# A change to a kernel

A Trainium2 kernel in raw Bass. Each change is traced through the code before it is run; then its result is given, and at the end why.

## The inputs

From the reference program:

~~~python
kernel_name = 'mk_perceiver_d1_seqx_r8_4521a3'
~~~

The reference program's inputs, by name, type and shape:

~~~text
x: float32 [1, 128, 512]
ctx_4096: float32 [1, 2048, 512]
L0_xattn_Wq: float32 [512, 4096]
L0_xattn_Wk: float32 [512, 1024]
L0_xattn_Wv: float32 [512, 1024]
L0_xattn_Wo: float32 [4096, 512]
L0_xattn_q_norm_w: float32 [128]
L0_xattn_k_norm_w: float32 [128]
L0_attn_in_proj_w: float32 [10304, 512]
L0_attn_conv_weight: float32 [6144, 4]
L0_attn_conv_bias: float32 [6144]
L0_attn_dt_bias: float32 [64]
L0_attn_A_log: float32 [64]
L0_attn_D: float32 [64]
L0_attn_norm_weight: float32 [4096]
L0_attn_out_proj_w: float32 [512, 4096]
L0_ffn_weight: float32 [512, 512]
L0_ffn_bias: float32 [512]
L0_ffn_lora_A: float32 [3, 16, 512]
L0_ffn_lora_B: float32 [3, 512, 16]
L0_ffn_lora_start_indices: int32 [4]
~~~

## The kernel

This version passes the check below. Parts that the changes do not touch are left out, as marked.

~~~python
from contextlib import ExitStack
import numpy as np
import concourse.bass as bass
from concourse import mybir
F32 = mybir.dt.float32
F32R = mybir.dt.float32r
I32 = mybir.dt.int32
ALU = mybir.AluOpType
ACT = mybir.ActivationFunctionType
AX = mybir.AxisListType
P = 128
Q = 128
CTX = 2048
KV = CTX + Q
DM = 512
DC = DM // P
HD = 128
HEADS, GROUPS = 32, 8
HPG = HEADS // GROUPS
TILES = KV // P
CHUNK = 512
CHUNKS = CTX // CHUNK
PARTS = CHUNKS + 1
SCORE_BANKS = 7
KT_BATCH = 4
KT_BATCHES = -(-TILES // KT_BATCH)
KN_SLOTS = 2 * KT_BATCH
RMS_EPS = 1e-6
MH, MP, MN, MG = 64, 64, 128, 8
MI = MH * MP
GW = MI // MG
GH = MH // MG
CONV = MI + 2 * MG * MN
TAPS = 4
XBC_TILES = CONV // P
X_TILES = MI // P
BLK = 512
XBC_BLKS, GATE_BLKS = CONV // BLK, MI // BLK
TPB = BLK // P
LN_EPS = 1e-5
ADAPTERS, RANK = 3, 16
AR = ADAPTERS * RANK
def perceiver_program(nc, x, ctx_t, wq, wkv, wo, q_norm, k_norm, w_xbc, w_gate, w_dt, conv_w, conv_b,
                      dt_bias, a_log, d_skip, norm_w, w_out, ffn_w, ffn_b, lora_a, lora_b, starts, picks, out):
    st = ExitStack()
    with st:
        def sem(name):
            return st.enter_context(nc.semaphore(name))
        def sb(name, shape, dt=F32):
            return st.enter_context(nc.sbuf_tensor(name, shape, dt))
# ... lines 51 to 59 left out
        bank = [st.enter_context(nc.psum_tensor(f"bank{n}", [P, 512], F32)) for n in range(8)]
        at = ExitStack()
        def asb(name, shape, dt=F32):
            return at.enter_context(nc.sbuf_tensor(name, shape, dt))
# ... lines 64 to 112 left out
        after = sb("after", [P, P])
# ... lines 114 to 141 left out
        small_in = sem("small_in")
        ctx_in = [sem(f"ctx_in{n}") for n in range(CHUNKS)]
        wkv_in = sem("wkv_in")
        wx_in = sem("wx_in")
# ... lines 146 to 160 left out
        last_scores = sem("last_scores")
        scores = sem("scores")
        part_max_ok = sem("part_max_ok")
        max_ok = sem("max_ok")
# ... lines 165 to 175 left out
        qt_hi_ok = sem("qt_hi_ok")
        qt_lo_ok = sem("qt_lo_ok")
        kv_done = sem("kv_done")
        k_ms_ok = sem("k_ms_ok")
        k_rs_ok = sem("k_rs_ok")
        kn_ok = sem("kn_ok")
        v_hi_ok = sem("v_hi_ok")
        v_lo_ok = sem("v_lo_ok")
        k_tp = sem("k_tp")
        kt_hi_ok = sem("kt_hi_ok")
# ... lines 186 to 189 left out
        pv_done = sem("pv_done")
        o_hi_ok = sem("o_hi_ok")
        o_lo_ok = sem("o_lo_ok")
        wo_done = sem("wo_done")
        res_ok = sem("res_ok")
        dve_step = sem("dve_step")
        pool_step = sem("pool_step")
# ... lines 197 to 202 left out
        dt_done = sem("dt_done")
        blk_done = sem("blk_done")
        tap0_ok = sem("tap0_ok")
        taps_ok = sem("taps_ok")
        conv_ok = sem("conv_ok")
        x_tp = sem("x_tp")
        xs_ok = sem("xs_ok")
        gate_ok = sem("gate_ok")
        gatew_ok = sem("gatew_ok")
        sp_act = sem("sp_act")
        sp_dve = sem("sp_dve")
        dt_ok = sem("dt_ok")
        cb_done = sem("cb_done")
        gm_ok = sem("gm_ok")
        seg_ok = sem("seg_ok")
        seg_done = sem("seg_done")
        dec_ok = sem("dec_ok")
        mix_ok = sem("mix_ok")
        dtx_ok = sem("dtx_ok")
        xd_ok = sem("xd_ok")
        y_done = sem("y_done")
        y_ok = sem("y_ok")
        g_ms_ok = sem("g_ms_ok")
        g_rs_ok = sem("g_rs_ok")
        yn_ok = sem("yn_ok")
        y_tp = sem("y_tp")
        yt_ok = sem("yt_ok")
        op_done = sem("op_done")
        la_done = sem("la_done")
        lt_ok = sem("lt_ok")
        ffn_done = sem("ffn_done")
        fin_ok = sem("fin_ok")
        out_done = sem("out_done")
        LOOPED = GROUPS - 2
        SMALL2, FFN_LOADS = 7, 6
        N_BLKS = XBC_BLKS + GATE_BLKS
        W_OUT_AT = N_BLKS % 8
        N_SC = HPG * CHUNKS
        N_EX = HPG * PARTS
        PIECE = 512
        block = st.enter_context(nc.Block())
        q_bank, out_bank, key_bank = bank[2], bank[6], bank[7]
        def exp_bank(j):
            return bank[j % 2]
        def kv_bank(j):
            return bank[3 + j % 3]
        def wo_bank(h):
            return bank[5 + h % 2]
        def exps_before(n):
            return n // CHUNKS * PARTS + n % CHUNKS + 1
        def batch_tiles(b):
            return range(KT_BATCH * b, min(KT_BATCH * b + KT_BATCH, TILES))
        @block.sync
        def _(sp):
            sp.dma_start(res[:, :], x).then_inc(x_in, 16)
            sp.dma_start(wkv_raw[:, :, :], wkv[0]).then_inc(wkv_in, 16)
            for n in range(CHUNKS):
                sp.dma_start(probs[:, :, n * CHUNK:(n + 1) * CHUNK], ctx_t[:, :, n * CHUNK:(n + 1) * CHUNK])\
                    .then_inc(ctx_in[n], 16)
                if n == 0:
                    sp.dma_start(wx_raw[:, :, :], wq[0]).then_inc(wx_in, 16)
                    sp.dma_start(qkw[:, 0:1], q_norm).then_inc(small_in, 16)
                    sp.dma_start(qkw[:, 1:2], k_norm).then_inc(small_in, 16)
            sp.wait_ge(wq_ok, 1)
            sp.dma_start(wx_raw[:, :, :], wq[1]).then_inc(wx_in, 16)
            def load(dst, src, g, done):
                src = src[g] if isinstance(g, int) else src[bass.ds(g, 1)].rearrange("g p c n -> p (g c) n")
                sp.dma_start(dst[:, :, :], src).then_inc(done, 16)
            def group(i, more, more_q):
                if more:
                    sp.wait_ge(wkv_ok, i + 1)
                    load(wkv_raw, wkv, i + 1, wkv_in)
                    sp.wait_ge(wq_ok, i + 2)
                else:
                    sp.wait_ge(wo_ok, i)
                load(wx_raw, wo, i, wx_in)
                if more_q:
                    sp.wait_ge(wo_ok, i + 1)
                    load(wx_raw, wq, i + 2, wx_in)
            with sp.Fori(0, LOOPED) as i:
                group(i, True, True)
            group(LOOPED, True, False)
            group(LOOPED + 1, False, False)
            sp.wait_ge(kv_done, TILES * GROUPS)
            w_blocks = [w_xbc[n] for n in range(XBC_BLKS)] + [w_gate[n] for n in range(GATE_BLKS)]
            for n in range(8):
                sp.dma_start(w_in[n][:, :, :], w_blocks[n]).then_inc(w_in_in[n], 16)
            sp.wait_ge(res_ok, HPG * GROUPS + 1)
            for dst, src in ((wdt[:, :, :], w_dt), (cw[:, :, :], conv_w), (cb[:, :], conv_b),
                             (dtb[:, :], dt_bias.broadcast_to([P, MH])), (alog[:, :], a_log.broadcast_to([P, MH])),
                             (dskip[:, :], d_skip.broadcast_to([P, MH]))):
                sp.dma_start(dst, src).then_inc(small2_in, 16)
            sp.dma_start(gate[:, :], norm_w.broadcast_to([P, MI])).then_inc(small2_in, 16)
            for dst, src in ((lw[:, :, :], ffn_w), (la[:, :, :], lora_a), (lb[:, :], lora_b),
                             (lbias[:, :], ffn_b.broadcast_to([P, DM])), (lst[:, :], starts.broadcast_to([AR, 4])),
# ... lines 298 to 309 left out
        def _(pool):
            steps = [0]
            def link(ins):
                steps[0] += 1
                ins.then_inc(pool_step, 1)
                pool.wait_ge(pool_step, steps[0])
# ... lines 316 to 323 left out
            def layernorm_root(n):
                pool.wait_ge(ln_var, n)
                nc.gpsimd.tensor_tensor(rstd[:, :], mv[:, 1:2], neghalf[:, 0:1], ALU.pow).then_inc(ln_rs, 1)
            def flat(t):
                return t[:, :, :].rearrange("p c n -> p (c n)")
            def split_wkv(p):
                pool.wait_ge(wkv_in, p * 16 + 16)
                pool.wait_ge(kv_done, p * TILES)
                r, h, l = flat(wkv_raw), flat(wkv_hi), flat(wkv_lo)
                nc.gpsimd.tensor_tensor(h, r, zero1[:, 0:1].broadcast_to([P, DC * 2 * HD]), ALU.add).then_inc(wkv_hi_ok, 1)
                pool.wait_ge(wkv_hi_ok, p + 1)
                nc.gpsimd.tensor_tensor(l, r, h, ALU.subtract).then_inc(wkv_ok, 1)
            def lo_quarter(hi_ok, count, k, hi, lo, done):
                pool.wait_ge(hi_ok, count + (k + 1))
                part = nc.gpsimd.tensor_tensor(lo[:, k, :], wx_raw[:, k, :], hi[:, k, :], ALU.subtract)
                if k == 3:
                    part.then_inc(done, 1)
            def key_root(p, j):
                pool.wait_ge(k_ms_ok, p * TILES + (j + 1))
                nc.gpsimd.tensor_tensor(k_rs[:, j:j + 1], k_ms[:, j:j + 1], rms_eps[:, 0:1], ALU.add).then_inc(k_rs_ok, 1)
                pool.wait_ge(k_rs_ok, p * (2 * TILES) + (2 * j + 1))
                nc.gpsimd.tensor_tensor(k_rs[:, j:j + 1], k_rs[:, j:j + 1], neghalf[:, 0:1], ALU.pow).then_inc(k_rs_ok, 1)
            def query_root(p):
                pool.wait_ge(q_ms_ok, p + 1)
                nc.gpsimd.tensor_tensor(q_rs[:, :], q_ms[:, :], inv_hd[:, :], ALU.mult).then_inc(q_rs_ok, 1)
                pool.wait_ge(q_rs_ok, p * 3 + 1)
                nc.gpsimd.tensor_tensor(q_rs[:, :], q_rs[:, :], rms_eps[:, :], ALU.add).then_inc(q_rs_ok, 1)
                pool.wait_ge(q_rs_ok, p * 3 + 2)
                nc.gpsimd.tensor_tensor(q_rs[:, :], q_rs[:, :], neghalf[:, 0:HPG], ALU.pow).then_inc(q_rs_ok, 1)
# ... lines 353 to 355 left out
            for j in range(TILES):
# ... lines 357 to 359 left out
                if j >= 13:
                    lo_quarter(wq_hi_ok, 4, j - 13, wq_hi, wq_lo, wq_ok)
            def group(i, more, more_q):
                if more:
                    split_wkv(i + 1)
                for j in range(TILES):
                    if more:
                        key_root(i + 1, j)
                        if j == 2:
                            query_root(i + 1)
                    if j in (3, 5, 7, 9):
                        lo_quarter(wo_hi_ok, i * 4, (j - 3) // 2, wo_hi, wo_lo, wo_ok)
                    if j in (10, 12, 14, 16) and more_q:
                        lo_quarter(wq_hi_ok, i * 4 + 8, (j - 10) // 2, wq_hi, wq_lo, wq_ok)
            with pool.Fori(0, LOOPED) as i:
                group(i, True, True)
            group(LOOPED, True, False)
            group(LOOPED + 1, False, False)
            pool.wait_ge(res_ok, HPG * GROUPS + 1)
            link(nc.gpsimd.memset(after[:, :], 1.0))
            link(nc.gpsimd.memset(upto[:, :], 1.0))
# ... lines 381 to 409 left out
        def _(act):
            def hi_part(dst, src, done):
                nc.scalar.activation(dst, src, ACT.Copy).then_inc(done, 1)
            def key_squares(p, j):
                act.wait_ge(kv_done, p * TILES + (j + 1))
                if not (isinstance(p, int) and j == 0):
                    act.wait_ge(k_ms_ok, p * TILES + j)
                nc.scalar.activation(junk[:, :], kv_bank(j)[:, 0:HD], ACT.Square, scale=HD ** -0.5,
                                     accum_out=k_ms[:, j:j + 1]).then_inc(k_ms_ok, 1)
            def values_hi(j):
                hi_part(v_hi[:, j, :], kv_bank(j)[:, HD:2 * HD], v_hi_ok)
            def keys_hi(p, b):
                t = batch_tiles(b)
                act.wait_ge(k_tp, p * KT_BATCHES + (b + 1))
                hi_part(kt_hi[:, t.start * P:t.stop * P], key_bank[:, 0:len(t) * P], kt_hi_ok)
            def queries_raw(p):
                act.wait_ge(q_done, p + 1)
                nc.scalar.activation(q_raw[:, :, :].rearrange("p h d -> p (h d)"), q_bank[:, :], ACT.Copy)\
                    .then_inc(q_raw_ok, 1)
            def queries_hi(p):
                act.wait_ge(qt_ok, p + 1)
                hi_part(qt_hi[:, :], q_tmp[:, :, :].rearrange("p h d -> p (h d)"), qt_hi_ok)
            def exps_hi(i, j):
                act.wait_ge(p_tp, i * TILES + (j + 1))
                if j >= 2:
                    act.wait_ge(pv_done, i * TILES + (j - 1))
                hi_part(pt_hi[j % 2][:, :], exp_bank(j)[:, :], pt_hi_ok)
            def hi_quarter(k, hi, done):
                hi_part(hi[:, k, :], wx_raw[:, k, :], done)
            act.wait_ge(ctx_in[0], 16)
            hi_part(kv_hi[:, :, 0:CHUNK], probs[:, :, 0:CHUNK], ctx_hi_ok)
            act.wait_ge(ln_tp, 1)
            hi_part(kv_hi[:, :, CTX:KV], bank[0][:, :].rearrange("p (c n) -> p c n", c=DC), xt_hi_ok)
            act.wait_ge(wx_in, 16)
            for k in range(4):
                hi_quarter(k, wq_hi, wq_hi_ok)
            for n in range(1, CHUNKS):
                act.wait_ge(ctx_in[n], 16)
                hi_part(kv_hi[:, :, n * CHUNK:(n + 1) * CHUNK], probs[:, :, n * CHUNK:(n + 1) * CHUNK], ctx_hi_ok)
            for j in range(TILES):
                key_squares(0, j)
                values_hi(j)
                if j == 4:
                    queries_raw(0)
                if j >= 6 and (j - 6) % KT_BATCH == 0:
                    keys_hi(0, (j - 6) // KT_BATCH)
                if j == 14:
                    queries_hi(0)
                if 10 <= j < 14:
                    if j == 10:
                        act.wait_ge(wx_in, 32)
                    hi_quarter(j - 10, wq_hi, wq_hi_ok)
            keys_hi(0, 3)
            keys_hi(0, 4)
            def group(i, more, more_q):
                for h in range(HPG):
                    act.wait_ge(max_ok, i * HPG + (h + 1))
                    for c in range(PARTS):
                        if c < CHUNKS:
                            src, dst = bank[(CHUNKS * h + c) % SCORE_BANKS][:, :], probs[:, h, c * CHUNK:(c + 1) * CHUNK]
                        else:
                            src, dst = key_bank[:, h * P:(h + 1) * P], probs[:, h, CTX:KV]
                        nc.scalar.activation(dst, src, ACT.Exp, bias=neg_max[:, h:h + 1],
                                             accum_out=part_sum[:, h, c:c + 1]).then_inc(exp_ok, 1)
                if more:
                    queries_raw(i + 1)
                exps_hi(i, 0)
                if more:
                    key_squares(i + 1, 0)
                for j in range(TILES):
                    if j + 1 < TILES:
                        exps_hi(i, j + 1)
                        if more and j + 2 < TILES:
                            key_squares(i + 1, j + 1)
                    act.wait_ge(pv_done, i * TILES + (j + 1))
                    if j + 1 == TILES:
                        hi_part(o_hi[:, :], out_bank[:, :], o_hi_ok)
                    if more:
                        values_hi(j)
                        if j + 2 == TILES:
                            key_squares(i + 1, j + 1)
                        if j == 7:
                            queries_hi(i + 1)
                        if j in (5, 9, 13, 15):
                            keys_hi(i + 1, 3 if j == 15 else (j - 5) // KT_BATCH)
                    if 1 <= j <= 4:
                        if j == 1:
                            act.wait_ge(wx_in, i * 32 + (48 if more else 32))
                            act.wait_ge(wo_done, i * HPG + 1)
                        hi_quarter(j - 1, wo_hi, wo_hi_ok)
                    if more_q and 10 <= j <= 13:
                        if j == 10:
                            act.wait_ge(wx_in, i * 32 + 64)
                            act.wait_ge(q_done, i + 2)
                        hi_quarter(j - 10, wq_hi, wq_hi_ok)
                if more:
                    keys_hi(i + 1, 4)
            with act.Fori(0, LOOPED) as i:
                group(i, True, True)
            group(LOOPED, True, False)
            group(LOOPED + 1, False, False)
            act.wait_ge(ln_tp, 2)
            nc.scalar.activation(xnt[:, :, :].rearrange("p c n -> p (c n)"), bank[0][:, :], ACT.Copy).then_inc(xnt_ok, 1)
            act.wait_ge(small2_in, 16 * SMALL2)
            nc.scalar.activation(neg_a[:, :], alog[:, :], ACT.Exp).then_inc(sp_act, 1)
            act.wait_ge(sp_dve, 2)
            nc.scalar.activation(sp_t[:, 2, :], sp_t[:, 1, :], ACT.Exp).then_inc(sp_act, 1)
            act.wait_ge(sp_dve, 3)
            nc.scalar.activation(sp_t[:, 4, :], sp_t[:, 3, :], ACT.Ln).then_inc(sp_act, 1)
            def last_tap(n):
                act.wait_ge(blk_done, n + 1)
                if n >= 2:
                    act.wait_ge(conv_ok, n - 1)
                for t in range(TPB):
                    k = TPB * n + t
                    last = nc.scalar.activation(cacc[n % 2][:, t, :], bank[2 + n % 2][:, t * P:(t + 1) * P], ACT.Identity,
                                                scale=cw[:, k, TAPS - 1:TAPS], bias=cb[:, k:k + 1])
                last.then_inc(tap0_ok, 1)
            def conv_silu(n):
                act.wait_ge(taps_ok, n + 1)
                if n < GATE_BLKS:
                    if n >= 2:
                        act.wait_ge(x_tp, n - 1)
                    dst = xc_t[n % 2][:, :, :]
                else:
                    dst = bc_t[:, TPB * (n - GATE_BLKS):TPB * (n - GATE_BLKS + 1), :]
                nc.scalar.activation(dst, cacc[n % 2][:, :, :], ACT.Silu).then_inc(conv_ok, 1)
            def x_back(n):
                act.wait_ge(x_tp, n + 1)
                nc.scalar.activation(xs[:, n * BLK:(n + 1) * BLK], bank[4 + n % 2][:, :], ACT.Copy).then_inc(xs_ok, 1)
# ... lines 540 to 551 left out
            for g in range(MG + 3):
                if g < MG:
                    for half in range(2):
                        act.wait_ge(seg_done, 2 * g + half + 1)
                        if g >= 2 and half == 0:
                            act.wait_ge(y_done, g - 1)
                        nc.scalar.activation(dec[g % 2][:, 4 * half:4 * half + 4, :].rearrange("p h n -> p (h n)"),
# ... lines 559 to 574 left out
        def _(dve):
            steps = [0]
            def link(ins):
                steps[0] += 1
                ins.then_inc(dve_step, 1)
                dve.wait_ge(dve_step, steps[0])
            def lo_part(dst, src, hi, done):
                nc.vector.tensor_tensor(dst, src, hi, ALU.subtract).then_inc(done, 1)
            def layernorm(n):
                link(nc.vector.bn_stats(stats[:, :], res[:, :]))
                link(nc.vector.bn_aggr(mv[:, :], stats[:, :]))
                nc.vector.tensor_scalar(mv[:, 1:2], mv[:, 1:2], LN_EPS, None, ALU.add).then_inc(ln_var, 1)
                dve.wait_ge(ln_rs, n)
                nc.vector.tensor_scalar(xn[:, :], res[:, :], mv[:, 0:1], rstd[:, 0:1], ALU.subtract, ALU.mult)\
                    .then_inc(ln_out, 1)
            def keys_normed(p, j):
                dve.wait_ge(k_rs_ok, p * (2 * TILES) + (2 * j + 2))
                if j >= KN_SLOTS:
                    dve.wait_ge(k_tp, p * KT_BATCHES + (j // KT_BATCH - 1))
                nc.vector.tensor_scalar(kn[:, j % KN_SLOTS, :], kv_bank(j)[:, 0:HD], k_rs[:, j:j + 1], None, ALU.mult)\
                    .then_inc(kn_ok, 1)
            def values_lo(p, j):
                dve.wait_ge(v_hi_ok, p * TILES + (j + 1))
                lo_part(v_lo[:, j, :], kv_bank(j)[:, HD:2 * HD], v_hi[:, j, :], v_lo_ok)
            def keys_lo(p, b):
                t = batch_tiles(b)
                s = slice(t.start * P, t.stop * P)
                dve.wait_ge(kt_hi_ok, p * KT_BATCHES + (b + 1))
                lo_part(kt_lo[:, s], key_bank[:, 0:len(t) * P], kt_hi[:, s], kt_lo_ok)
            def queries_squares(p):
                dve.wait_ge(q_raw_ok, p + 1)
                nc.vector.tensor_tensor(q_tmp[:, :, :], q_raw[:, :, :], q_raw[:, :, :], ALU.mult).then_inc(q_sq_ok, 1)
                dve.wait_ge(q_sq_ok, p + 1)
                nc.vector.tensor_reduce(q_ms[:, :], q_tmp[:, :, :], AX.X, ALU.add).then_inc(q_ms_ok, 1)
            def queries_normed(p):
                dve.wait_ge(q_rs_ok, p * 3 + 3)
                nc.vector.tensor_tensor(q_tmp[:, :, :], q_raw[:, :, :], q_rs[:, :].unsqueeze(2).broadcast_to([P, HPG, HD]),
                                        ALU.mult).then_inc(qn_ok, 1)
            def queries_weighted(p):
                dve.wait_ge(q_tp, p + 1)
                nc.vector.tensor_scalar(q_tmp[:, :, :].rearrange("p h d -> p (h d)"), q_bank[:, :], qkw[:, 2:3], None,
                                        ALU.mult).then_inc(qt_ok, 1)
            def queries_lo(p):
                dve.wait_ge(qt_hi_ok, p + 1)
                lo_part(qt_lo[:, :], q_tmp[:, :, :].rearrange("p h d -> p (h d)"), qt_hi[:, :], qt_lo_ok)
            def exps_lo(i, j):
                dve.wait_ge(pt_hi_ok, i * TILES + (j + 1))
                lo_part(pt_lo[j % 2][:, :], exp_bank(j)[:, :], pt_hi[j % 2][:, :], pt_lo_ok)
            dve.sem_inc(res_ok, 1)
            dve.wait_ge(x_in, 16)
            dve.wait_ge(const_ok, 5)
            layernorm(1)
            dve.wait_ge(small_in, 32)
            link(nc.vector.tensor_scalar(qkw[:, 2:3], qkw[:, 0:1], qkw[:, 1:2], float(HD) ** -0.5, ALU.mult, ALU.mult))
            dve.wait_ge(wkv_in, 16)
            nc.vector.tensor_copy(wkv_hi[:, :, :], wkv_raw[:, :, :]).then_inc(wkv_hi_ok, 1)
            dve.wait_ge(wkv_hi_ok, 1)
            lo_part(wkv_lo[:, :, :], wkv_raw[:, :, :], wkv_hi[:, :, :], wkv_ok)
            for n in range(CHUNKS):
                s = slice(n * CHUNK, (n + 1) * CHUNK)
                dve.wait_ge(ctx_hi_ok, n + 1)
                lo_part(kv_lo[:, :, s], probs[:, :, s], kv_hi[:, :, s], ctx_lo_ok)
                if n == 0:
                    dve.wait_ge(xt_hi_ok, 1)
                    lo_part(kv_lo[:, :, CTX:KV], bank[0][:, :].rearrange("p (c n) -> p c n", c=DC), kv_hi[:, :, CTX:KV],
                            xt_lo_ok)
            for j in range(TILES):
                values_lo(0, j)
                if j == 5:
                    queries_squares(0)
                if j >= 1:
                    keys_normed(0, j - 1)
                if j >= 6 and (j - 6) % KT_BATCH == 0:
                    keys_lo(0, (j - 6) // KT_BATCH)
                if j == 11:
                    queries_normed(0)
                if j == 13:
                    queries_weighted(0)
                if j == 15:
                    queries_lo(0)
            keys_normed(0, TILES - 1)
            keys_lo(0, 3)
            keys_lo(0, 4)
            def chunk_maximum(i, n):
                dve.wait_ge(scores, i * N_SC + (n + 1))
                nc.vector.tensor_reduce(part_max[:, n // CHUNKS, n % CHUNKS:n % CHUNKS + 1], bank[n % SCORE_BANKS][:, :],
                                        AX.X, ALU.max).then_inc(part_max_ok, 1)
            def latents_maxima(i):
                dve.wait_ge(last_scores, i + 1)
                nc.vector.tensor_reduce(part_max[:, :, CHUNKS], key_bank[:, :].rearrange("p (h n) -> p h n", h=HPG),
                                        AX.X, ALU.max).then_inc(part_max_ok, 1)
            def head_maximum(i, h):
                dve.wait_ge(part_max_ok, i * (N_SC + 1) + (CHUNKS * (h + 1) + 1))
                nc.vector.tensor_reduce(neg_max[:, h:h + 1], part_max[:, h, :], AX.X, ALU.max, negate=True)\
                    .then_inc(max_ok, 1)
            for c in range(CHUNKS):
                chunk_maximum(0, c)
            latents_maxima(0)
            head_maximum(0, 0)
            def group(i, more):
                for h in range(1, HPG):
                    for c in range(CHUNKS):
                        chunk_maximum(i, CHUNKS * h + c)
                    head_maximum(i, h)
                exps_lo(i, 0)
                for j in range(TILES):
                    if j + 1 < TILES:
                        exps_lo(i, j + 1)
                    if j == 2:
                        dve.wait_ge(exp_ok, i * N_EX + N_EX)
                        nc.vector.tensor_reduce(row_sum[:, :], part_sum[:, :, :], AX.X, ALU.add).then_inc(sum_ok, 1)
                        dve.wait_ge(sum_ok, i + 1)
                        nc.vector.reciprocal(inv_sum[:, :], row_sum[:, :]).then_inc(inv_ok, 1)
                    if j + 1 == TILES:
                        dve.wait_ge(o_hi_ok, i + 1)
                        lo_part(o_lo[:, :], out_bank[:, :], o_hi[:, :], o_lo_ok)
                    if more:
                        values_lo(i + 1, j)
                        keys_normed(i + 1, j)
                        if j == 1:
                            queries_squares(i + 1)
                        if j == 3:
                            queries_normed(i + 1)
                        if j == 6:
                            queries_weighted(i + 1)
                        if j == 8:
                            queries_lo(i + 1)
                        if j in (5, 9, 13, 15):
                            keys_lo(i + 1, 3 if j == 15 else (j - 5) // KT_BATCH)
                if more:
                    chunk_maximum(i + 1, 0)
                    keys_lo(i + 1, 4)
                    for c in range(1, CHUNKS):
                        chunk_maximum(i + 1, c)
                    latents_maxima(i + 1)
                    head_maximum(i + 1, 0)
                for h in range(HPG):
                    dve.wait_ge(wo_done, i * HPG + (h + 2))
                    dve.wait_ge(res_ok, i * HPG + (h + 1))
                    if h == 0:
                        dve.wait_ge(inv_ok, i + 1)
                    nc.vector.scalar_tensor_tensor(out=res[:, :], in0=wo_bank(h)[:, :], scalar=inv_sum[:, h:h + 1],
                                                   in1=res[:, :], op0=ALU.mult, op1=ALU.add).then_inc(res_ok, 1)
            with dve.Fori(0, LOOPED) as i:
                group(i, True)
            group(LOOPED, True)
            group(LOOPED + 1, False)
            dve.wait_ge(res_ok, HPG * GROUPS + 1)
            layernorm(2)
            dve.wait_ge(small2_in, 16 * SMALL2)
            dve.wait_ge(dt_done, 1)
            X, NA, E, U, L, T = (sp_t[:, k, :] for k in range(6))
            nc.vector.tensor_tensor(X, bank[1][:, 0:MH], dtb[:, :], ALU.add).then_inc(sp_dve, 1)
            dve.wait_ge(sp_dve, 1)
            nc.vector.scalar_tensor_tensor(out=NA, in0=X, scalar=-1.0, in1=X, op0=ALU.mult, op1=ALU.min).then_inc(sp_dve, 1)
            dve.wait_ge(sp_act, 2)
            nc.vector.tensor_scalar(U, E, 1.0, None, ALU.add).then_inc(sp_dve, 1)
            dve.wait_ge(sp_dve, 3)
            link(nc.vector.tensor_scalar(T, U, -1.0, None, ALU.add))
            link(nc.vector.tensor_scalar(NA, T, 0.0, None, ALU.is_equal))
            link(nc.vector.tensor_tensor(T, T, NA, ALU.add))
            link(nc.vector.reciprocal(T, T))
            link(nc.vector.tensor_tensor(T, T, E, ALU.mult))
            dve.wait_ge(sp_act, 3)
            link(nc.vector.tensor_tensor(T, T, L, ALU.mult))
            link(nc.vector.tensor_tensor(NA, NA, E, ALU.mult))
            link(nc.vector.tensor_tensor(T, T, NA, ALU.add))
            nc.vector.scalar_tensor_tensor(out=dt[:, :], in0=X, scalar=zero1[:, 0:1], in1=T, op0=ALU.max, op1=ALU.add)\
                .then_inc(dt_ok, 1)
            dve.wait_ge(dt_ok, 1)
            nc.vector.scalar_tensor_tensor(out=a_dt[:, :], in0=dt[:, :], scalar=-1.0, in1=neg_a[:, :],
                                           op0=ALU.mult, op1=ALU.mult).then_inc(dt_ok, 1)
            for n in range(XBC_BLKS):
                dve.wait_ge(tap0_ok, n + 1)
                for back in range(1, TAPS):
                    for t in range(TPB):
                        k = TPB * n + t
                        last = nc.vector.scalar_tensor_tensor(
                            out=cacc[n % 2][:, t, back:Q], in0=bank[2 + n % 2][:, t * P:(t + 1) * P - back],
                            scalar=cw[:, k, TAPS - 1 - back:TAPS - back], in1=cacc[n % 2][:, t, back:Q],
                            op0=ALU.mult, op1=ALU.add)
# ... lines 756 to 764 left out
            def segments(g):
                if g >= 2:
                    dve.wait_ge(seg_done, 2 * (g - 1))
                nc.vector.tensor_tensor(seg[g % 2][:, :, :], a_dt[:, g * GH:(g + 1) * GH].unsqueeze(2).broadcast_to([P, GH, P]),
                                        after[:, :].unsqueeze(1).broadcast_to([P, GH, P]), ALU.mult).then_inc(seg_ok, 1)
# ... lines 770 to 808 left out
        def _(pe):
            def split_product(dst, a_hi, a_lo, b_hi, b_lo, start, stop):
                nc.tensor.matmul(dst, a_hi, b_hi, start=start, stop=False)
                nc.tensor.matmul(dst, a_hi, b_lo, start=False, stop=False)
                return nc.tensor.matmul(dst, a_lo, b_hi, start=False, stop=stop)
            def rows_transposed(n):
                pe.wait_ge(ln_out, n)
                for c in range(DC):
                    last = nc.tensor.transpose(bank[0][:, c * P:(c + 1) * P], xn[:, c * P:(c + 1) * P], ident[:, :])
                last.then_inc(ln_tp, 1)
            def queries():
                for c in range(DC):
                    last = split_product(q_bank[:, :], kv_hi[:, c, CTX:KV], kv_lo[:, c, CTX:KV], wq_hi[:, c, :], wq_lo[:, c, :],
                                         c == 0, c == DC - 1)
                last.then_inc(q_done, 1)
            def queries_transposed(p):
                pe.wait_ge(qn_ok, p + 1)
                for h in range(HPG):
                    last = nc.tensor.transpose(q_bank[:, h * P:(h + 1) * P], q_tmp[:, h, :], ident[:, :])
                last.then_inc(q_tp, 1)
            def keys_values(p, j):
                if j >= 3:
                    pe.wait_ge(v_lo_ok, p * TILES + (j - 2))
                    pe.wait_ge(kn_ok, p * TILES + (j - 2))
                t = slice(j * P, (j + 1) * P)
                for c in range(DC):
                    last = split_product(kv_bank(j)[:, 0:2 * HD], kv_hi[:, c, t], kv_lo[:, c, t], wkv_hi[:, c, :], wkv_lo[:, c, :],
                                         c == 0, c == DC - 1)
                last.then_inc(kv_done, 1)
            def keys_transposed(p, b):
                t = batch_tiles(b)
                pe.wait_ge(kn_ok, p * TILES + t.stop)
                if b >= 1:
                    pe.wait_ge(kt_lo_ok, p * KT_BATCHES + b)
                for k, j in enumerate(t):
                    last = nc.tensor.transpose(key_bank[:, k * P:(k + 1) * P], kn[:, j % KN_SLOTS, :], ident[:, :])
                last.then_inc(k_tp, 1)
            pe.sem_inc(wo_done, 1)
            pe.wait_ge(const_ok, 5)
            rows_transposed(1)
            for j in range(TILES):
                if j == 0:
                    pe.wait_ge(wkv_ok, 1)
                if j < CTX // P and j % (CHUNK // P) == 0:
                    pe.wait_ge(ctx_lo_ok, j // (CHUNK // P) + 1)
                if j == TILES - 1:
                    pe.wait_ge(xt_lo_ok, 1)
                if j == 4:
                    pe.wait_ge(wq_ok, 1)
                    pe.wait_ge(xt_lo_ok, 1)
                    queries()
                if j == 13:
                    queries_transposed(0)
                keys_values(0, j)
                if j >= 6 and (j - 6) % KT_BATCH == 0:
                    keys_transposed(0, (j - 6) // KT_BATCH)
            keys_transposed(0, 3)
            keys_transposed(0, 4)
            def chunk_scores(i, n):
                h, c = n // CHUNKS, n % CHUNKS
                s, k = slice(h * P, (h + 1) * P), slice(c * CHUNK, (c + 1) * CHUNK)
                split_product(bank[n % SCORE_BANKS][:, :], qt_hi[:, s], qt_lo[:, s], kt_hi[:, k], kt_lo[:, k], True, True)\
                    .then_inc(scores, 1)
            def latents_scores(p):
                pe.wait_ge(kt_lo_ok, p * KT_BATCHES + KT_BATCHES)
                for h in range(HPG):
                    s = slice(h * P, (h + 1) * P)
                    last = split_product(key_bank[:, s], qt_hi[:, s], qt_lo[:, s], kt_hi[:, CTX:KV], kt_lo[:, CTX:KV], True, True)
                last.then_inc(last_scores, 1)
            pe.wait_ge(qt_lo_ok, 1)
            pe.wait_ge(kt_lo_ok, CHUNKS)
            pe.wait_ge(v_lo_ok, TILES - 1)
            for c in range(CHUNKS):
                chunk_scores(0, c)
            latents_scores(0)
            def group(i, more):
                def exps_transposed(j):
                    if j == 0:
                        pe.wait_ge(exp_ok, i * N_EX + exps_before(14))
                    elif j == 1:
                        pe.wait_ge(exp_ok, i * N_EX + exps_before(15))
                    elif j == 2:
                        pe.wait_ge(exp_ok, i * N_EX + N_EX)
                    if j >= 2:
                        pe.wait_ge(pt_lo_ok, i * TILES + (j - 1))
                    for h in range(HPG):
                        last = nc.tensor.transpose(exp_bank(j)[:, h * P:(h + 1) * P], probs[:, h, j * P:(j + 1) * P],
                                                   ident[:, :])
                    last.then_inc(p_tp, 1)
                for n in range(CHUNKS, N_SC):
                    if n == 4:
                        pe.wait_ge(v_lo_ok, i * TILES + TILES)
                        pe.wait_ge(kn_ok, i * TILES + TILES)
                    elif n == 5:
                        pe.wait_ge(res_ok, i * HPG + 1)
                    elif n >= SCORE_BANKS:
                        pe.wait_ge(exp_ok, i * N_EX + exps_before(n - SCORE_BANKS))
                    chunk_scores(i, n)
                if more:
                    pe.wait_ge(wq_ok, i + 2)
                    pe.wait_ge(exp_ok, i * N_EX + exps_before(9))
                    queries()
                    pe.wait_ge(wkv_ok, i + 2)
                    pe.wait_ge(exp_ok, i * N_EX + exps_before(10))
                    keys_values(i + 1, 0)
                    pe.wait_ge(exp_ok, i * N_EX + exps_before(11))
                    keys_values(i + 1, 1)
                exps_transposed(0)
                exps_transposed(1)
                for j in range(TILES):
                    if 1 <= j < TILES - 1:
                        exps_transposed(j + 1)
                    if more and j in (5, 9, 13):
                        keys_transposed(i + 1, (j - 5) // KT_BATCH)
                    if more and j == 5:
                        queries_transposed(i + 1)
                    pe.wait_ge(pt_lo_ok, i * TILES + (j + 1))
                    split_product(out_bank[:, :], v_hi[:, j, :], v_lo[:, j, :], pt_hi[j % 2][:, :], pt_lo[j % 2][:, :],
                                  j == 0, j == TILES - 1).then_inc(pv_done, 1)
                    if more and j + 2 < TILES - 1:
                        keys_values(i + 1, j + 2)
                    if more and j + 2 == TILES:
                        keys_values(i + 1, j + 1)
                        keys_transposed(i + 1, 3)
                if more:
                    pe.wait_ge(qt_lo_ok, i + 2)
                    for c in range(CHUNKS):
                        if c == 3:
                            keys_transposed(i + 1, 4)
                            pe.wait_ge(v_lo_ok, i * TILES + (2 * TILES - 1))
                            pe.wait_ge(kn_ok, i * TILES + (2 * TILES - 1))
                        chunk_scores(i + 1, c)
                    latents_scores(i + 1)
                pe.wait_ge(wo_ok, i + 1)
                pe.wait_ge(o_lo_ok, i + 1)
                for h in range(HPG):
                    s = slice(h * P, (h + 1) * P)
                    if h >= 2:
                        pe.wait_ge(res_ok, i * HPG + h)
                    split_product(wo_bank(h)[:, :], o_hi[:, s], o_lo[:, s], wo_hi[:, h, :], wo_lo[:, h, :], True, True)\
                        .then_inc(wo_done, 1)
            with pe.Fori(0, LOOPED) as i:
                group(i, True)
            group(LOOPED, True)
            group(LOOPED + 1, False)
            def product(dst, lhs, rhs):
                for c in range(DC):
                    last = nc.tensor.matmul(dst, lhs(c), rhs(c), start=c == 0, stop=c == DC - 1)
                return last
            rows_transposed(2)
            pe.wait_ge(xnt_ok, 1)
            pe.wait_ge(small2_in, 16 * SMALL2)
            product(bank[1][:, 0:MH], lambda c: xnt[:, c, :], lambda c: wdt[:, c, :]).then_inc(dt_done, 1)
            def x_transposed(n):
                pe.wait_ge(conv_ok, n + 1)
                if n >= 2:
                    pe.wait_ge(xs_ok, n - 1)
                for t in range(TPB):
                    last = nc.tensor.transpose(bank[4 + n % 2][:, t * P:(t + 1) * P], xc_t[n % 2][:, t, :], ident[:, :])
                last.then_inc(x_tp, 1)
            for n in range(XBC_BLKS + GATE_BLKS):
                pe.wait_ge(w_in_in[n % 8], 16 * (n // 8 + 1))
                w = w_in[n % 8]
                if n < XBC_BLKS:
                    if n >= 2:
                        pe.wait_ge(taps_ok, n - 1)
                    for t in range(TPB):
                        s = slice(t * P, (t + 1) * P)
                        last = product(bank[2 + n % 2][:, s], lambda c: w[:, c, s], lambda c: xnt[:, c, :])
                    last.then_inc(blk_done, 1)
                else:
                    if n < XBC_BLKS + 2:
                        pe.wait_ge(taps_ok, n - 1)
                    else:
                        pe.wait_ge(gate_ok, n - 1 - XBC_BLKS)
                    product(bank[2 + n % 2][:, :], lambda c: xnt[:, c, :], lambda c: w[:, c, :]).then_inc(blk_done, 1)
                if 2 <= n < X_TILES // TPB + 2:
                    x_transposed(n - 2)
            for g in range(MG + 3):
                if g < MG:
                    if g >= 1:
                        pe.wait_ge(gm_ok, g)
                    else:
                        pe.wait_ge(conv_ok, XBC_BLKS)
                        pe.wait_ge(const_ok, 6)
                    nc.tensor.matmul(bank[6][:, 0:P], bc_t[:, g, :], bc_t[:, MG + g, :], start=True, stop=True).then_inc(cb_done, 1)
# ... lines 995 to 1025 left out
                if g >= 3:
# ... lines 1027 to 1029 left out
                    for t in range(TPB):
                        last = nc.tensor.matmul(bank[7][:, :], yt[k % 2][:, t, :], w_in[(W_OUT_AT + k) % 8][:, t, :],
                                                start=k == 0 and t == 0, stop=k == MG - 1 and t == TPB - 1)
                    last.then_inc(op_done, 1)
            rows_transposed(3)
# ... lines 1035 to 1041 left out
def kernel(**inputs):
    from concourse import bacc
    from concourse.bass_utils import run_bass_kernel_spmd
    def a(name):
        return np.asarray(inputs[name])
    def chunks(m):
        return np.ascontiguousarray(m.reshape(-1, P, m.shape[1]).transpose(1, 0, 2))
    def column_blocks(m, width):
        return np.ascontiguousarray(m.reshape(m.shape[0] // P, P, -1, width).transpose(2, 1, 0, 3))
    wk, wv = (column_blocks(a(f"L0_xattn_{n}"), HD) for n in ("Wk", "Wv"))
    w_in = a("L0_attn_in_proj_w").T
# ... lines 1053 to 1079 left out
    for name, v in arrays.items():
        given[f"in_{name}"] = np.ascontiguousarray(v)
        args.append(nc.dram_tensor(f"in_{name}", v.shape, mybir.dt.from_np(v.dtype), kind="ExternalInput").ap())
    args.append(nc.dram_tensor("layer_out", (Q, DM), F32, kind="ExternalOutput").ap())
    perceiver_program(nc, *args)
    r = run_bass_kernel_spmd(nc, [given], core_ids=[0])
    return r.results[0]["layer_out"].reshape(1, Q, DM)
~~~

## The check

Each version is built for the chip and then run in the instruction-level simulator with its race detector on. The run must end, and the outputs must be finite and agree with the reference within bounds. A version can fail by a data race, a semaphore race, a deadlock, NaN or inf, wrong values, a read of memory that it has not written, or a refusal by the build. The simulator fills memory that was never written with NaN and refuses most reads of bytes that still belong to an earlier tile.

## Change 1, to the kernel above

~~~diff
--- before.py
+++ after.py
@@ -247,7 +247,8 @@
         def kv_bank(j):
             return bank[3 + j % 3]
         def wo_bank(h):
-            return bank[5 + h % 2]
+            return bank[4 + (h + 1) % 3]
+        SCORE_ORDER = [1, 2, 0] + list(range(3, HPG * CHUNKS))
         def exps_before(n):
             return n // CHUNKS * PARTS + n % CHUNKS + 1
         def batch_tiles(b):
@@ -479,15 +480,13 @@
                 for j in range(TILES):
                     if j + 1 < TILES:
                         exps_hi(i, j + 1)
-                        if more and j + 2 < TILES:
+                        if more:
                             key_squares(i + 1, j + 1)
                     act.wait_ge(pv_done, i * TILES + (j + 1))
                     if j + 1 == TILES:
                         hi_part(o_hi[:, :], out_bank[:, :], o_hi_ok)
                     if more:
                         values_hi(j)
-                        if j + 2 == TILES:
-                            key_squares(i + 1, j + 1)
                         if j == 7:
                             queries_hi(i + 1)
                         if j in (5, 9, 13, 15):
@@ -656,7 +655,7 @@
             keys_lo(0, 3)
             keys_lo(0, 4)
             def chunk_maximum(i, n):
-                dve.wait_ge(scores, i * N_SC + (n + 1))
+                dve.wait_ge(scores, i * N_SC + (SCORE_ORDER.index(n) + 1))
                 nc.vector.tensor_reduce(part_max[:, n // CHUNKS, n % CHUNKS:n % CHUNKS + 1], bank[n % SCORE_BANKS][:, :],
                                         AX.X, ALU.max).then_inc(part_max_ok, 1)
             def latents_maxima(i):
@@ -667,8 +666,8 @@
                 dve.wait_ge(part_max_ok, i * (N_SC + 1) + (CHUNKS * (h + 1) + 1))
                 nc.vector.tensor_reduce(neg_max[:, h:h + 1], part_max[:, h, :], AX.X, ALU.max, negate=True)\
                     .then_inc(max_ok, 1)
-            for c in range(CHUNKS):
-                chunk_maximum(0, c)
+            for n in SCORE_ORDER[:CHUNKS]:
+                chunk_maximum(0, n)
             latents_maxima(0)
             head_maximum(0, 0)
             def group(i, more):
@@ -686,11 +685,18 @@
                         dve.wait_ge(sum_ok, i + 1)
                         nc.vector.reciprocal(inv_sum[:, :], row_sum[:, :]).then_inc(inv_ok, 1)
                     if j + 1 == TILES:
+                        if more:
+                            keys_normed(i + 1, j)
+                            for n in SCORE_ORDER[:2]:
+                                chunk_maximum(i + 1, n)
                         dve.wait_ge(o_hi_ok, i + 1)
                         lo_part(o_lo[:, :], out_bank[:, :], o_hi[:, :], o_lo_ok)
                     if more:
                         values_lo(i + 1, j)
-                        keys_normed(i + 1, j)
+                        if j == 0:
+                            keys_normed(i + 1, 0)
+                        if j + 1 < TILES - 1:
+                            keys_normed(i + 1, j + 1)
                         if j == 1:
                             queries_squares(i + 1)
                         if j == 3:
@@ -702,10 +708,9 @@
                         if j in (5, 9, 13, 15):
                             keys_lo(i + 1, 3 if j == 15 else (j - 5) // KT_BATCH)
                 if more:
-                    chunk_maximum(i + 1, 0)
+                    chunk_maximum(i + 1, SCORE_ORDER[2])
                     keys_lo(i + 1, 4)
-                    for c in range(1, CHUNKS):
-                        chunk_maximum(i + 1, c)
+                    chunk_maximum(i + 1, SCORE_ORDER[3])
                     latents_maxima(i + 1)
                     head_maximum(i + 1, 0)
                 for h in range(HPG):
@@ -877,9 +882,9 @@
                 last.then_inc(last_scores, 1)
             pe.wait_ge(qt_lo_ok, 1)
             pe.wait_ge(kt_lo_ok, CHUNKS)
-            pe.wait_ge(v_lo_ok, TILES - 1)
-            for c in range(CHUNKS):
-                chunk_scores(0, c)
+            pe.wait_ge(v_lo_ok, TILES)
+            for n in SCORE_ORDER[:CHUNKS]:
+                chunk_scores(0, n)
             latents_scores(0)
             def group(i, more):
                 def exps_transposed(j):
@@ -897,8 +902,7 @@
                     last.then_inc(p_tp, 1)
                 for n in range(CHUNKS, N_SC):
                     if n == 4:
-                        pe.wait_ge(v_lo_ok, i * TILES + TILES)
-                        pe.wait_ge(kn_ok, i * TILES + TILES)
+                        pe.wait_ge(res_ok, i * HPG)
                     elif n == 5:
                         pe.wait_ge(res_ok, i * HPG + 1)
                     elif n >= SCORE_BANKS:
@@ -915,6 +919,8 @@
                     keys_values(i + 1, 1)
                 exps_transposed(0)
                 exps_transposed(1)
+                if more:
+                    keys_values(i + 1, 2)
                 for j in range(TILES):
                     if 1 <= j < TILES - 1:
                         exps_transposed(j + 1)
@@ -922,29 +928,31 @@
                         keys_transposed(i + 1, (j - 5) // KT_BATCH)
                     if more and j == 5:
                         queries_transposed(i + 1)
+                    if more and j == TILES - 1:
+                        keys_transposed(i + 1, 3)
+                        pe.wait_ge(qt_lo_ok, i + 2)
+                        for n in SCORE_ORDER[:2]:
+                            chunk_scores(i + 1, n)
                     pe.wait_ge(pt_lo_ok, i * TILES + (j + 1))
                     split_product(out_bank[:, :], v_hi[:, j, :], v_lo[:, j, :], pt_hi[j % 2][:, :], pt_lo[j % 2][:, :],
                                   j == 0, j == TILES - 1).then_inc(pv_done, 1)
-                    if more and j + 2 < TILES - 1:
+                    if more and 1 <= j < TILES - 2:
                         keys_values(i + 1, j + 2)
-                    if more and j + 2 == TILES:
-                        keys_values(i + 1, j + 1)
-                        keys_transposed(i + 1, 3)
                 if more:
-                    pe.wait_ge(qt_lo_ok, i + 2)
-                    for c in range(CHUNKS):
-                        if c == 3:
-                            keys_transposed(i + 1, 4)
-                            pe.wait_ge(v_lo_ok, i * TILES + (2 * TILES - 1))
-                            pe.wait_ge(kn_ok, i * TILES + (2 * TILES - 1))
-                        chunk_scores(i + 1, c)
+                    chunk_scores(i + 1, SCORE_ORDER[2])
+                    keys_transposed(i + 1, 4)
+                    pe.wait_ge(v_lo_ok, i * TILES + (2 * TILES - 1))
+                    pe.wait_ge(kn_ok, i * TILES + (2 * TILES - 1))
+                    chunk_scores(i + 1, SCORE_ORDER[3])
                     latents_scores(i + 1)
                 pe.wait_ge(wo_ok, i + 1)
                 pe.wait_ge(o_lo_ok, i + 1)
                 for h in range(HPG):
                     s = slice(h * P, (h + 1) * P)
-                    if h >= 2:
-                        pe.wait_ge(res_ok, i * HPG + h)
+                    if h == 2 and more:
+                        pe.wait_ge(v_lo_ok, i * TILES + 2 * TILES)
+                    if h == 3:
+                        pe.wait_ge(res_ok, i * HPG + 2)
                     split_product(wo_bank(h)[:, :], o_hi[:, s], o_lo[:, s], wo_hi[:, h, :], wo_lo[:, h, :], True, True)\
                         .then_inc(wo_done, 1)
             with pe.Fori(0, LOOPED) as i:
~~~

### Trace

1. Hunks in order.
 - `wo_bank`: banks for h=0..3 go from 5,6,5,6 to 5,6,4,5. New `SCORE_ORDER` = 1,2,0,3,4,...,15.
 - ACT: `key_squares(i + 1, j + 1)` runs for every j≤15; the late copy for tile 16 goes.
 - DVE: `chunk_maximum` waits on `SCORE_ORDER.index(n) + 1`; the first four follow that order.
 - DVE group: at j=16, `keys_normed(16)` and maxima 1, 2 precede `o_lo`; `keys_normed` runs one tile ahead.
 - DVE tail: maximum 0, `keys_lo(4)`, maximum 3.
 - PE prologue waits `v_lo_ok` 17; order 1,2,0,3.
 - PE n=4 waits `res_ok` i*4 in place of `v_lo_ok` and `kn_ok`.
 - PE: key/value tile 2 moves before the loop, tile 16 to j=14; batch 3 and scores 1, 2 go before the last PV; new waits at wo h=2 and h=3.

2. Are all 17 key/value tiles still made once? Tiles 0, 1, 2 come before the loop; `1 <= j < TILES - 2` gives j=1..14, tiles 3..16. `kv_done` rises by 17 per group in tile order.

3. Is bank 5 free for the early tile 2? Its last score is n=12, with `exps_before(12)`=16. `exps_transposed(1)` has already waited for `exps_before(15)`=19, and one ACT stream makes those counts. Tile 2 has no `j >= 3` wait and needs none, because the previous wo users of bank 5 were drained by the `res_ok` wait at n=5. Free.

4. Do the per-tile rings still turn?
 - Early trip: PE j=1 issues tile 3, waiting for the first `v_lo_ok` and `kn_ok` of the group; DVE j=0 gives both.
 - DVE j=0 also does `keys_normed(1)`, which needs `key_squares(1)`, issued by ACT at j=0 before its `pv_done` wait, and tile 1, made before the loop.
 - Middle: DVE j=10 wants `k_rs` of tile 11. Pool reaches `key_root(11)` only after the wq quarter at j=10, which needs ACT's `hi_quarter(0)` at j=10. That needs PV 10, hence `exps_lo(10)`, issued at DVE j=9. No cycle. Likewise DVE j=12 needs ACT j=11, hence `exps_lo(11)` at DVE j=10.
 - Early Pool stop: `key_root(4)` follows the wo quarter of j=3, supplied by ACT j=1; DVE asks at j=3.
 - Last: ACT j=15 squares tile 16, made at PE j=14, before needing anything later.

5. Are the `kn` slots safe with DVE one tile ahead? Tile 8 waits for `k_tp` 1 at DVE j=7; batch 0 is transposed at PE j=5 and needs only four tiles, ready at DVE j=2. Tile 12 waits for 2 (PE j=9) and tile 16 for 3 (PE j=13). These close without depending on the waiter.

6. Can the block at PE j=16 deadlock or overwrite? `keys_transposed(3)` needs `kn_ok` through tile 15 (DVE j=14) and `kt_lo_ok` 3 (DVE j=13). It raises `k_tp` before the scores, so ACT `keys_hi(3)` and DVE `keys_lo(3)` at j=15 proceed. `exps_lo(16)` stands at the head of DVE j=15, so PV 16 can run.
 - Score 1 writes bank 1, where tile 15's transposed exps were: PE waited for `pt_lo_ok` i*17+16 at j=15.
 - Score 2 writes bank 2, the query bank: the `qt_lo_ok` i+2 wait follows `queries_weighted`.
 - Keys for chunks 1 and 2 are batches 1 and 2, covered by `kt_lo_ok` 3.

7. Scores 0 and 3: bank 0 held tile 16's exps, cleared by PV 16's `pt_lo_ok` i*17+17. Bank 3 held tile 15; the wait i*17+33 is the sixteenth `v_lo_ok` of the next group, and `kn_ok` is also waited. Chunk 3 needs batch 3, and `keys_transposed(4)` waits `kt_lo_ok` 4 first.

8. Maxima: `scores` reaches 1,2,3,4 for n=1,2,0,3, and `index` gives 1,2,3,4. For n≥4 the index is n. `head_maximum(…,0)` still waits for five `part_max_ok`, after four chunks and latents. Exps follow `max_ok`.

9. wo banks. h=0, bank 5: tile 14's readers are covered by i*17+33. h=1, bank 6: `o_lo_ok` follows both readers of `out_bank`. h=2, bank 4: tile 16; `v_lo_ok` i*17+34 covers `values_hi` and `values_lo`, and `kn_ok` 17 was waited by `keys_transposed(4)`. h=3 reuses bank 5: with the initial increment, `res_ok` i*4+2 means h=0 was read. In the last group banks 4 and 5 held scores 11 and 12, and all exps were waited at `exps_transposed(2)`.

10. Next group: n=4 in bank 4 needs h=2 of group i-1 read, which is (i-1)*4+4 = i*4. n=5 needs h=3, i*4+1. n=6 needs h=1, earlier still. At i=0 the zero wait passes, but the prologue waited for 17 `v_lo_ok` and `keys_transposed(0,4)` for 17 `kn_ok`. Closed.

11. Do ACT and DVE now meet in one bank? DVE `keys_normed(J+1)` at j=J reads columns 0:128 of `kv_bank(J+1)`. ACT `values_hi(J+1)` reads columns 128:256 after PV J+1, which needs only `exps_lo(J+1)`, issued earlier on DVE. Nothing printed orders those reads. Before, `values_lo(J)` preceded `keys_normed(J)`, and its `v_hi_ok` wait separated them. The Trainium skill counts a ScalarE read with a VectorE read of one bank and quadrant as a collision on the chip, disjoint columns included. The bytes are disjoint and neither access writes, so it is no ordinary data race; whether the simulator raises it the printed lines do not show. This stays open.

12. Weighing: counts, rings, bank reuse and operand forms all close; no new buffer or dtype appears. The riskiest new write is wo h=2 into bank 4, closed by `pe.wait_ge(v_lo_ok, i * TILES + 2 * TILES)` and by `res_ok` i*4 at the next n=4. The only remaining exposure is the read-with-read bank overlap of step 11, possible rather than certain. A pass is more likely than not, with B the alternative.

Verdict before the run: it passes the check (chance of passing: 66 in 100).

### Result

The version failed with a data race.

~~~text
PsumBankConflict: PSUM bank conflict (core 0): Activation READ(bank4) and the earlier DVE READ(bank4) both use PSUM bank 4, partitions 0-31, and nothing orders them: the earlier instruction is DVE instruction #82 and engine Activation is only synchronized with DVE instructions through #79.
Prior Instruction I-1781 : DVE TensorScalarPtr wait:S[k_rs_ok]>=R[DVE_tmp_1778] out=[dt.float32@kn_set+128:[[1024, 128], [1, 128]]] in=[dt.float32@bank4_set:[[512, 128], [1, 128]], dt.float32@k_rs_set+1:[[17, 128], [1, 1]]] op0=AluOpType.mult reverse0=False op1=AluOpType.bypass reverse1=False apply_transpose=False is_tensor_scalar_addr=False is_scalar_tensor_tensor=False is_tensor_tensor_scan=False negate_second_output=False  update:S[kn_ok]++1
Current Instruction I-834 : ACT Activation wait:S[pv_done]>=R[Activation_tmp_812] out=[dt.float32r@v_hi_set+128:[[2176, 128], [1, 128]]] in=[dt.float32@bank4_set+128:[[512, 128], [1, 128]], 0, 1, 0] func=ActivationFunctionType.Copy  update:S[v_hi_ok]++1
  F
~~~

## Trying a fix

Step 11 found this. DVE #82 writes `kn` at +128 and reads `k_rs` at +1, so it is `keys_normed` of tile 1, issued at j=0. Activation's `v_hi` at +128 is `values_hi(1)`. Both read bank 4, and `pv_done` does not cover #82. A `kn_ok` wait must order them, except at tile 0, where `v_hi_ok` already does.

~~~diff
--- before.py
+++ after.py
@@ -487,4 +487,6 @@
                         hi_part(o_hi[:, :], out_bank[:, :], o_hi_ok)
                     if more:
+                        if j >= 1:
+                            act.wait_ge(kn_ok, i * TILES + (TILES + j + 1))
                         values_hi(j)
                         if j == 7:
~~~

Tiles 1 to 16 are now normed before ACT copies their values, and `values_lo` still waits for `v_hi_ok`. The new risk is a cycle. DVE norms tile j at j-1 from squares that ACT issued at j-1, and tile 16 before `o_hi_ok`. Pool's quarters before `key_root(j)` need only earlier ACT trips. Tile 0 keeps its old order. Counts follow one DVE stream, so a pass is likely, unless another bank conflict was hidden. Chance of passing: 87 in 100.

The patched version passed the check.

The pass confirms that the `kn_ok` wait orders the reported pair without a deadlock and that no other conflict is left in this run; the patched version was not run on a chip. The wait cures the fault: it orders the two reads that share a bank, and the ACT instructions behind it wait as well. It keeps all of change 1. No other printed place needs mending.

## Why change 1 failed

The rule, from the message: two engines' accesses to one PSUM bank and partition group must be ordered, even read with read on different columns. The kernel before the change had that order: `values_lo(i + 1, j)` waited on `v_hi_ok` before DVE issued `keys_normed(i + 1, j)`.

A chip could be harmed: the Trainium skill's PSUM page measures `PSUM_COLLISION` and wrong data for a ScalarE read with a VectorE read when they overlap, disjoint columns included.

The trace in hindsight. Step 11 found the exact pair and wrote "Nothing printed orders those reads", then left it open with "whether the simulator raises it the printed lines do not show". The check runs with the race detector on, and the step itself had cited the collision rule for ScalarE and VectorE reads. Treating "neither access writes" as a mitigation was unsupported under that rule. Step 12 then called the exposure "possible rather than certain" and ranked a pass above it, though no order exists between the two reads.

Step 11 also covered only the reads moved to `keys_normed(J+1)` at j=J. Tile 16, moved ahead of `o_lo`, is likewise unordered with `values_hi(16)`: before PV 16, PE waits for no `kn_ok` beyond tile 15. In the patched version the wait at j=16, for `i * TILES + 34`, covers it; that pair's failure was not run by itself. The deciding steps 4, 6 and 9 hold.

To carry over. When a change moves one engine's PSUM access relative to another engine's access to the same bank and the same 32-partition group, check that a semaphore still orders the two, in either order, even when both only read and their columns differ. An unordered pair found there is a failure of this check, not an open question.
